# A change to a kernel

A Trainium2 kernel in raw Bass. Each change is traced through the code before it is run; then its result is given, and at the end why.

## The inputs

From the reference program:

~~~python
kernel_name = 'mk_macaron_d1_jaxref_r8_86c20f'
_drawn_inputs = setup_inputs
def setup_inputs(seed: int=0):
    np.random.seed(seed)
    _w = jnp.asarray
    def _L0_attn_setup():
        import jax, jax.numpy as jnp
        import numpy as np
        H = 512
        D = H // 4
        key = jax.random.key(seed)
        k1, k2, k3, k4, k5 = jax.random.split(key, 5)
        x = jax.random.normal(k1, (4, 512, H), dtype=jnp.float32)
        s_in = 1.0 / np.sqrt(H)
        Wqkv = jax.random.normal(k2, (H, 3 * D), dtype=jnp.float32) * s_in
        bqkv = jax.random.normal(k3, (3 * D,), dtype=jnp.float32) * 0.01
        Wo = jax.random.normal(k4, (D, H), dtype=jnp.float32) * (1.0 / np.sqrt(D))
        bo = jax.random.normal(k5, (H,), dtype=jnp.float32) * 0.01
        return {'x': x, 'Wqkv': Wqkv, 'bqkv': bqkv, 'Wo': Wo, 'bo': bo}
    _L0_attn_in = _L0_attn_setup()
    def _L0_ffn_setup():
        import jax, jax.numpy as jnp
        import numpy as np
        DIM = 512
        INTER = 128
        E = 16
        GROUPS = 4
        LIM = 2
        K = 2
        SHARED_INTER = 2 * INTER
        SCALE = 1.0
        key = jax.random.key(seed)
        ks = jax.random.split(key, 16)
        def n(k, shape, s=0.02):
            return jax.random.normal(k, shape, jnp.float32) * s
        return {'x': jax.random.normal(ks[0], (1, 256, DIM), jnp.float32), 'router_w': n(ks[1], (DIM, E)), 'router_b': n(ks[2], (E,)), 'router_bias': n(ks[3], (E,), 1.0), 'ew1': n(ks[4], (E, DIM, INTER)), 'eb1': n(ks[5], (E, INTER)), 'ew2': n(ks[6], (E, DIM, INTER)), 'eb2': n(ks[7], (E, INTER)), 'ew3': n(ks[8], (E, INTER, DIM)), 'eb3': n(ks[9], (E, DIM)), 'sw1': n(ks[10], (DIM, SHARED_INTER)), 'sb1': n(ks[11], (SHARED_INTER,)), 'sw2': n(ks[12], (DIM, SHARED_INTER)), 'sb2': n(ks[13], (SHARED_INTER,)), 'sw3': n(ks[14], (SHARED_INTER, DIM)), 'sb3': n(ks[15], (DIM,))}
    _L0_ffn_in = _L0_ffn_setup()
    _d = {'L0_attn_x': _L0_attn_in['x'], 'L0_attn_Wqkv': _L0_attn_in['Wqkv'], 'L0_attn_bqkv': _L0_attn_in['bqkv'], 'L0_attn_Wo': _L0_attn_in['Wo'], 'L0_attn_bo': _L0_attn_in['bo'], 'L0_ffn_router_w': _L0_ffn_in['router_w'], 'L0_ffn_router_b': _L0_ffn_in['router_b'], 'L0_ffn_router_bias': _L0_ffn_in['router_bias'], 'L0_ffn_ew1': _L0_ffn_in['ew1'], 'L0_ffn_eb1': _L0_ffn_in['eb1'], 'L0_ffn_ew2': _L0_ffn_in['ew2'], 'L0_ffn_eb2': _L0_ffn_in['eb2'], 'L0_ffn_ew3': _L0_ffn_in['ew3'], 'L0_ffn_eb3': _L0_ffn_in['eb3'], 'L0_ffn_sw1': _L0_ffn_in['sw1'], 'L0_ffn_sb1': _L0_ffn_in['sb1'], 'L0_ffn_sw2': _L0_ffn_in['sw2'], 'L0_ffn_sb2': _L0_ffn_in['sb2'], 'L0_ffn_sw3': _L0_ffn_in['sw3'], 'L0_ffn_sb3': _L0_ffn_in['sb3']}
    _x0 = _d['L0_attn_x']
    _d['L0_attn_x'] = jax.random.normal(jax.random.fold_in(jax.random.key(seed), 1), (4, 512, 512), dtype=_x0.dtype)
    del _x0
    return _d
def setup_inputs(seed=0):
    import zlib
    import numpy as np
    out = dict(_drawn_inputs(seed))
    spreads = {}
    factors = {'L0_attn_bqkv': 5.206,
     'L0_attn_bo': 5.815,
     'L0_ffn_router_w': 8.0,
     'L0_ffn_router_b': 198.504,
     'L0_ffn_eb1': 8.0,
     'L0_ffn_eb2': 8.0,
     'L0_ffn_sb1': 33.4,
     'L0_ffn_sb2': 32.104}
    for name, (base, spread) in spreads.items():
        noise = np.random.default_rng([zlib.crc32(name.encode()), seed]).standard_normal(out[name].shape)
        drawn = base * np.exp(spread * noise) if base else spread * noise
        out[name] = jnp.asarray(drawn.astype(out[name].dtype))
    for name, factor in factors.items():
        out[name] = (out[name] * factor).astype(out[name].dtype)
    return out
~~~

## The kernel

This version passes the check below. Parts that the changes do not touch are left out, as marked.

~~~python
import concourse.bass as bass
from concourse import mybir
from contextlib import ExitStack
P = 128
D = 512
KC = D // P
T = 2048
NT = T // P
G = 4
GT = NT // G
GW = GT * P
E = 16
# ... lines 13 to 15 left out
SI = 256
SF = SI // P
# ... lines 18 to 23 left out
WS = 32.0
# ... lines 25 to 43 left out
def macaron_kernel(nc, x_in, keep_in, once_in, rw_in, w12_in, w3_in, sw12_in, sw3_in, wqkv_in, wo_in, bo_in, out):
    F32, F16, BF16, I32, U32 = mybir.dt.float32, mybir.dt.float16, mybir.dt.bfloat16, mybir.dt.int32, mybir.dt.uint32
    ALU, ACT, AX = mybir.AluOpType, mybir.ActivationFunctionType, mybir.AxisListType
    with ExitStack() as ctx:
# ... lines 48 to 55 left out
        sw3 = sb("sw3", [P, SF, 2, D], F16)
        rw = sb("rw", [P, KC, 2, E], F16)
        keep = sb("keep", [P, NKEEP])
        bo = sb("bo", [P, D])
        x = sb("x", [P, NT, D])
        b12 = sb("b12", [P, 2 * FI], BF16)
        b3 = sb("b3", [P, D], BF16)
        tri = sb("tri", [P, P], BF16)
        ones = sb("ones", [P, P], BF16)
        sel_sb3 = sb("sel_sb3", [P, P], BF16)
        sel_bv = sb("sel_bv", [P, P], BF16)
        eoh = sb("eoh", [P, NBP], BF16)
        gates = sb("gates", [P, TOPK, NT])
        EIDS = 3
        eid = sb("eid", [1, NBP + 4], I32)
        gidx = sb("gidx", [P, NBP], U32)
        sidx = sb("sidx", [P, NBP], U32)
        gi = sb("gi", [P, RING], U32)
        si = sb("si", [P, RING], U32)
        st6 = sb("st6", [P, 2, GT, 6])
        mv = sb("mv", [P, 3 * G, GT, 2])
        veps = sb("veps", [P, 3 * G, GT])
        rstd = sb("rstd", [P, 3 * G, GT])
        mhalf = sb("mhalf", [P, GT])
        nmax = sb("nmax", [P, GT])
        rsum = sb("rsum", [P, GT])
        rinv = sb("rinv", [P, GT])
        s16 = sb("s16", [P, 16 * 6])
        xn = sb("xn", [P, 2, D])
        xT = sb("xT", [P, 3, KC, GW])
        shared = sb("shared", [P, 4 * 512])
        work = sb("work", [P, 5888])
        sh_h = shared[:, 0:1024].rearrange("p (f n) -> p f n", f=SF)
        sh_p = [shared[:, 1536:2048].bitcast(F16).rearrange("p (v n) -> p v n", v=2),
                shared[:, 0:512].bitcast(F16).rearrange("p (v n) -> p v n", v=2)]
        xTp = xT[:, :, :, :].rearrange("p s c n -> p (s c n)").bitcast(F16).rearrange("p (s c v n) -> p s c v n", s=3, c=KC, v=2)
        PIECE = 512
# ... lines 93 to 99 stand in the diff
        w3p = w3[:, :].bitcast(F16)
        raw_sw12 = w12[:, 0:KC * 2 * SI].rearrange("p (c n) -> p c n", c=KC)
        raw_sw3 = w12[:, 2048:2048 + SF * D].rearrange("p (f n) -> p f n", f=SF)
        raw_rw = w12[:, 3072:3072 + KC * E].rearrange("p (c n) -> p c n", c=KC)
        sh_u = shared[:, 1024:1536]
        wqkv = work[:, 0:1536].rearrange("p (c n) -> p c n", c=KC)
        wo = work[:, 1536:2048]
        qT, kT = work[:, 2048:2560], work[:, 2560:3072]
        v = work[:, 3072:3584].rearrange("p (t n) -> p t n", t=GT)
        prob = work[:, 3584:4608].rearrange("p (s n) -> p s n", s=2)
        pT = work[:, 4608:5632].rearrange("p (s t n) -> p s t n", s=2, t=GT)
        oT = work[:, 5632:5888].rearrange("p (s n) -> p s n", s=2)
        r32 = [work[:, 5632 + n * TOPK * NT:5632 + (n + 1) * TOPK * NT] for n in range(6)]
        slot_f, r_f, b_f = r32[0:3]
        slot_i, r_i, b_i = (a.bitcast(I32) for a in r32[3:6])
        sh_z = work[:, 4608:5632].rearrange("p (s n) -> p s n", s=2)
        ex1 = xT[:, 1, :, :].rearrange("p c n -> p (c n)")
        ex2 = xT[:, 2, :, :].rearrange("p c n -> p (c n)")
        xg = work[:, 2048:4096].rearrange("p (s n) -> p s n", s=RING)
        xgT = ex1[:, 0:1024].bitcast(F16).rearrange("p (s c v n) -> p s c v n", s=2, c=KC, v=2)
        yo = ex2[:, :].rearrange("p (s n) -> p s n", s=RING)
        e_silu = ex1[:, 1024:1280].rearrange("p (s n) -> p s n", s=2)
        e_h = ex1[:, 1280:1536].rearrange("p (s n) -> p s n", s=2)
        e_hT = ex1[:, 1536:1792].bitcast(F16).rearrange("p (s v n) -> p s v n", s=2, v=2)
        xn_slots = [xn[:, n, :] for n in range(2)] + [work[:, 2048 + n * D:2048 + (n + 1) * D] for n in range(5)]
        ident = keep[:, C_ID:C_ID + P]
        xn_d = [nc.dram_tensor(f"xn_d{l}", [T, D], F32) for l in range(2)]
        y_d = [nc.dram_tensor(f"y_d{l}", [TOPK * T, D], F32) for l in range(2)]
        keep_in_s, once_s, rw_s, x_s = sem("keep_loaded"), sem("once_loaded"), sem("rw_loaded"), [sem(f"x_loaded{g}") for g in range(G)]
        sw12_s, sw3_s, w12_s, w3_s = sem("sw12_loaded"), sem("sw3_loaded"), [sem(f"w12_loaded{n}") for n in range(2)], sem("w3_loaded")
        attw_s, bo_in_s = sem("attn_weights_loaded"), sem("attn_bias_loaded")
        bo_s = sem("attn_bias_added")
        consts_s = sem("consts_ready")
        sb2_s = sem("shared_bias_scaled")
        bn_s = sem("tile_stats_ready")
        mhalf_s = sem("mhalf_ready")
        vstep = sem("vector_step")
# ... lines 137 to 148 left out
        whi_s, wlo_s = sem("weights_high_parts"), sem("weights_low_parts")
# ... lines 150 to 175 left out
        STAT_ORDER = [("f0", g) for g in range(G)] + [("a", 0), ("a", 1), ("a", 2), ("f1", 0), ("a", 3), ("f1", 1), ("f1", 2), ("f1", 3)]
        LN_AT = {(*key, i): GT * n + i for n, key in enumerate(LN_ORDER) for i in range(GT)}
        def before_scores(g):
            return ("f1", g - 1) if 1 <= g < G - 1 else None
        def beside_softmax(g):
            return ("a", g + 1) if g < G - 1 else ("f1", G - 2)
        fills = [("f0", g, i) for g in range(G) for i in range(GT)] + [("a", 0, i) for i in range(GT)]
        for g in range(G):
# ... lines 184 to 187 left out
        fills += [("f1", G - 1, i) for i in range(GT)]
# ... lines 189 to 196 left out
        XT_SLOT = {("f0", g): g % 3 for g in range(G)} | {("a", g): 2 for g in range(G)} | {("f1", g): g % 3 for g in range(G)}
        SPLITS = [(raw_rw, rw[:, :, 0, :], rw[:, :, 1, :])]
        SPLITS += [(raw_sw12[:, c, :], sw12[:, c, 0, :], sw12[:, c, 1, :]) for c in range(KC)]
        SPLITS += [(raw_sw3[:, f, :], sw3[:, f, 0, :], sw3[:, f, 1, :]) for f in range(SF)]
        SMALL = len(SPLITS)
        for n in range(NP):
            width = 2 * FI if n < KC * E * 2 * FI // PIECE else D
            parts = flat[n].bitcast(F16).rearrange("p (e v n) -> p e v n", v=2, n=width)
            SPLITS += [(raw_at[n].rearrange("p (e n) -> p e n", n=width), parts[:, :, 0, :], parts[:, :, 1, :])]
        def weights_ready(eng, n):
            if n == 0:
                eng.wait_ge(rw_s, 16)
            elif n == 1:
                eng.wait_ge(sw12_s, 16)
            elif n == 1 + KC:
                eng.wait_ge(sw3_s, 16)
            elif n == SMALL:
                eng.wait_ge(w12_s[0], 16)
            elif n == SMALL + W12_FIRST:
                eng.wait_ge(w12_s[1], 16)
            elif n == SMALL + KC * E * 2 * FI // PIECE - 2:
                eng.wait_ge(w3_s, 48)
        share = lambda tiles, m: list(tiles)[m * len(tiles) // (2 * SF):(m + 1) * len(tiles) // (2 * SF)]
        SH = lambda l, g: l * G + g
# ... lines 221 to 231 left out
        def _(sp):
# ... lines 233 to 251 left out
            for g in range(2, G):
                sp.dma_start(x[:, g * GT:(g + 1) * GT, :], xv[:, g * GT:(g + 1) * GT, :]).then_inc(x_s[g], 16)
            sp.wait_ge(wlo_s, SMALL)
# ... lines 255 to 270 left out
        def _(pool):
# ... lines 272 to 274 left out
            def shared_part(l, g):
                u = SH(l, g)
                for f in range(SF):
                    pool.wait_ge(shact_s, u * 2 * SF + 2 * f + 2)
                    pool.tensor_tensor(sh_h[:, f, :], sh_h[:, f, :], sh_u, ALU.mult).then_inc(shmul_s, 1)
                    pool.wait_ge(shhi_s, u * SF + f + 1)
                    pool.tensor_tensor(sh_p[f][:, 1, :], sh_h[:, f, :], sh_p[f][:, 0, :], ALU.subtract).then_inc(shlo_s, 1)
                if g == G - 1:
                    first_gathers(l)
                for i in range(GT):
                    t = g * GT + i
                    pool.wait_ge(zc_s, u * GT + i + 1)
                    pool.tensor_tensor(x[:, t, :], x[:, t, :], sh_z[:, i % 2, :], ALU.add).then_inc(zadd_s, 1)
# ... lines 288 to 318 left out
                    scatter(l, b, b % RING)
            def attn_bias(g):
                for i in range(GT):
                    t = g * GT + i
                    pool.wait_ge(xn_s, LN_AT["a", g, i] + 1)
                    pool.tensor_tensor(x[:, t, :], x[:, t, :], bo[:, :], ALU.add).then_inc(bo_s, 1)
            pool.memset(mhalf[:, :], -0.5).then_inc(mhalf_s, 1)
            pool.wait_ge(mhalf_s, 1)
            for n in range(G):
                rsqrt(n)
            for g in range(G):
                shared_part(0, g)
            experts(0)
            pool.wait_ge(bo_in_s, 16)
            rsqrt(STAT_ORDER.index(("a", 0)))
            rsqrt(STAT_ORDER.index(("a", 1)))
            for g in range(G):
                attn_bias(g)
                if g + 2 < G:
                    rsqrt(STAT_ORDER.index(("a", g + 2)))
                rsqrt(STAT_ORDER.index(("f1", g)))
            for g in range(G):
                shared_part(1, g)
            experts(1)
        @block.scalar
        def _(act):
            def copy_T(kind, g, i):
                k = TR_AT[kind, g, i]
                act.wait_ge(tr_s, k + 1)
                if kind == "p":
                    dst = pT[:, i % 2, :, :]
                else:
                    dst = xT[:, XT_SLOT[kind, g], :, i * P:(i + 1) * P]
                if kind in ("f0", "f1"):
                    dst = xTp[:, XT_SLOT[kind, g], :, 0, i * P:(i + 1) * P]
                if kind in ("f0", "f1"):
                    t = g * GT + i
# ... lines 356 to 363 stand in the diff
                    nc.scalar.activation(sh_p[f][:, 0, :], sh_h[:, f, :], ACT.Copy).then_inc(shhi_s, 1)
                for m in range(2 * SF):
                    act.wait_ge(gu_s, u * 2 * SF + m + 1)
                    f = m // 2
                    if m % 2 == 0:
                        if u:
                            act.wait_ge(z_s, u * GT)
                        nc.scalar.activation(sh_h[:, f, :], bank[3][:, :], ACT.Silu, bias=keep[:, C_SB1 + f:C_SB1 + f + 1],
                                             scale=1.0 / WS).then_inc(shact_s, 1)
                    else:
                        if u or f:
                            act.wait_ge(shmul_s, u * SF + f)
                        nc.scalar.activation(sh_u, bank[4][:, :], ACT.Identity, bias=keep[:, C_SB2 + f:C_SB2 + f + 1]).then_inc(shact_s, 1)
                    for tile in share(beside_gate_up, m):
# ... lines 378 to 384 stand in the diff
                    if n >= 2:
                        act.wait_ge(zadd_s, n - 1)
# ... lines 387 to 392 stand in the diff
                    nc.scalar.activation([qT, kT][n], bank[3 + n][:, :], ACT.Identity, bias=keep[:, C_BQKV + n:C_BQKV + n + 1]).then_inc(qkvc_s, 1)
                else:
                    nc.scalar.activation(v, bank[5][:, :].rearrange("p (t n) -> p t n", t=GT), ACT.Copy).then_inc(qkvc_s, 1)
            def exp(g, i):
                act.wait_ge(nmax_s, g * GT + i + 1)
                nc.scalar.activation(prob[:, i % 2, :], bank[3 + i % 2][:, :], ACT.Exp, bias=nmax[:, i:i + 1], scale=SCALE,
                                     accum_out=rsum[:, i:i + 1]).then_inc(exp_s, 1)
            def copy_pv(g, i):
                n = g * GT + i
                act.wait_ge(pv_s, n + 1)
                nc.scalar.activation(oT[:, i % 2, :], bank[6][:, 0:P], ACT.Copy).then_inc(pvc_s, 1)
            def attention(g):
                attn_copies(g, 0)
                attn_copies(g, 1)
                if before_scores(g):
                    copy_T(*before_scores(g), 0)
                    copy_T(*before_scores(g), 1)
                exp(g, 0)
                exp(g, 1)
                if before_scores(g):
                    copy_T(*before_scores(g), 2)
                    copy_T(*before_scores(g), 3)
                attn_copies(g, 2)
                copy_T("p", g, 0)
                for i in range(GT):
                    if i < GT - 1:
                        copy_T(*beside_softmax(g), i)
                        copy_T("p", g, i + 1)
                    copy_pv(g, i)
                    if i + 2 < GT:
                        exp(g, i + 2)
                copy_T(*beside_softmax(g), GT - 1)
            def router_exp(l):
                act.wait_ge(lb_s, l + 1)
                nc.scalar.activation(work[:, 0:NT * E], work[:, 0:NT * E], ACT.Exp).then_inc(ex_s, 1)
            def block_act(l, b, s):
                q = l * NB + b
                act.wait_ge(egu_s, q + 1)
                nc.scalar.activation(e_silu[:, s, :], bank[3 + s][:, 0:FI], ACT.Silu, scale=1.0 / WS).then_inc(esilu_s, 1)
            def block_copy_T(l, b, s):
                act.wait_ge(gT_s, b + (l * NB + 1))
                nc.scalar.activation(xgT[:, s, :, 0, :], bank[s][:, :].rearrange("p (c n) -> p c n", c=KC), ACT.Copy).then_inc(gTc_s, 1)
            def experts(l):
                block_copy_T(l, 0, 0)
                with act.Fori(0, NB - 1, 2) as b:
                    for s in range(2):
# ... lines 439 to 450 stand in the diff
                copy_T("f0", 0, i)
            high_parts(0, 1)
            for i in range(2, GT):
                copy_T("f0", 0, i)
            high_parts(1, SMALL - 1)
# ... lines 456 to 467 stand in the diff
            for g in range(G):
                attention(g)
            shared_part(1, 0, (), [("f1", 3, i) for i in range(GT)])
            router_exp(1)
            for g in range(1, G):
                shared_part(1, g)
            experts(1)
            for t in range(NT):
                act.wait_ge(comb_s, NT + t + 1)
                act.dma_start(out[t * P:(t + 1) * P, :], x[:, t, :]).then_inc(out_s, 16)
            act.wait_ge(out_s, 16 * NT)
        @block.tensor
        def _(pe):
            def bank_free(k):
                if k >= 2:
                    pe.wait_ge(trc_s, k - 1)
                    if lows(k - 2):
                        pe.wait_ge(trlo_s, lows(k - 2))
            def product(o, lhs, rhs, start, stop):
                for l_part, r_part in ((0, 0), (0, 1), (1, 0)):
                    ins = pe.matmul(o, lhs(l_part), rhs(r_part), start=start and l_part + r_part == 0, stop=stop and l_part == 1)
                return ins
            def fill_T(kind, g, i):
                k = TR_AT[kind, g, i]
                pe.wait_ge(xn_s, LN_AT[kind, g, i] + 1)
                bank_free(k)
                for c in range(KC):
                    ins = pe.transpose(bank[k % 2][:, c * P:(c + 1) * P], xn_slots[XN_AT[LN_AT[kind, g, i]]][:, c * P:(c + 1) * P], ident)
                ins.then_inc(tr_s, 1)
            def router(l, g, i):
                kind = f"f{l}"
                t = g * GT + i
                pe.wait_ge(trlo_s, lows(TR_AT[kind, g, i]))
                if t == 0 and l == 0:
                    pe.wait_ge(wlo_s, 1)
                for c in range(KC):
                    ins = product(bank[2][:, t * E:(t + 1) * E], lambda v: xTp[:, XT_SLOT[kind, g], c, v, i * P:(i + 1) * P],
# ... lines 505 to 512 left out
            def flush():
                while waiting:
                    router(*waiting.pop())
            def shared_part(l, g, beside_gate_up=(), beside_down=()):
                u = SH(l, g)
                beside_down = list(beside_down)
                src = xTp[:, XT_SLOT[f"f{l}", g], :, :, :]
                pe.wait_ge(trlo_s, lows(TR_AT[f"f{l}", g, GT - 1]))
                if u == 0:
                    pe.wait_ge(wlo_s, 1 + KC)
                for m in range(2 * SF):
                    if u * 2 * SF + m >= 2:
                        pe.wait_ge(shact_s, u * 2 * SF + m - 1)
                    col = (m // 2) * P + (m % 2) * SI
                    for c in range(KC):
                        ins = product(bank[3 + m % 2][:, :], lambda v: sw12[:, c, v, col:col + P], lambda v: src[:, c, v, :],
                                      c == 0, c == KC - 1)
                    ins.then_inc(gu_s, 1)
                    for tile in share(beside_gate_up, m):
                        fill(*tile)
                def down(i, f):
                    n = u * GT + i
                    o = bank[5 + n % 3][:, :]
                    if f == 0:
                        if n >= 3:
                            pe.wait_ge(zc_s, n - 2)
                        if l and g == 0 and n % 3 == 2:
                            pe.wait_ge(att_s, NT)
                        pe.matmul(o, sel_sb3[:, :], b3[:, :], start=True, stop=False)
                    lhs, rhs = sh_p[f][:, :, i * P:(i + 1) * P], sw3[:, f, :, :]
                    pe.wait_ge(shhi_s, u * SF + f + 1)
                    pe.matmul(o, lhs[:, 0, :], rhs[:, 0, :], start=False, stop=False)
                    pe.matmul(o, lhs[:, 0, :], rhs[:, 1, :], start=False, stop=False)
                    pe.wait_ge(shlo_s, u * SF + f + 1)
                    ins = pe.matmul(o, lhs[:, 1, :], rhs[:, 0, :], start=False, stop=(f == SF - 1))
                    if f == SF - 1:
                        ins.then_inc(z_s, 1)
                        if beside_down:
                            fill(*beside_down.pop(0))
                if u == 0:
                    pe.wait_ge(wlo_s, SMALL)
                    pe.wait_ge(consts_s, 1)
                for i, f in ((0, 0), (1, 0), (2, 0), (0, 1), (1, 1), (2, 1), (3, 0), (3, 1)):
                    down(i, f)
                flush()
# ... lines 558 to 682 left out
            def experts(l):
                pe.wait_ge(index_s, l + 1)
                if l == 0:
                    pe.wait_ge(wlo_s, SMALL + NP)
# ... lines 687 to 696 left out
                ids = experts_of(0, first)
                pe.wait_ge(zc_s, NT * (l + 1))
                step(0, 0, 1, ids[0], None)
                for b in range(1, first):
                    step(b, b % 2, (b + 1) % RING, ids[b], ids[b - 1])
                with pe.Fori(0, (NB - 1) // turn) as n:
                    b = n * turn + first
                    ids = experts_of(b - 1, turn + 1)
                    for u in range(turn):
                        step(b + u, (first + u) % 2, (first + u + 1) % RING, ids[u + 1], ids[u])
                ids = experts_of(NB - 2, 2)
                step(NB - 1, 0, None, ids[1], ids[0])
                block_down(l, NB - 1, 0, ids[1])
            pe.wait_ge(keep_in_s, 16)
            for i in range(GT):
                fill("f0", 0, i)
            flush()
            shared_part(0, 0, [("f0", g, i) for g in (1, 2) for i in range(GT)], [("f0", 3, i) for i in range(GT)])
            shared_part(0, 1)
            prefix(0)
            shared_part(0, 2)
            table(0)
            shared_part(0, 3)
            experts(0)
            for i in range(GT):
                fill("a", 0, i)
            pe.wait_ge(attw_s, 32)
            for g in range(G):
                attention(g)
            shared_part(1, 0, (), [("f1", 3, i) for i in range(GT)])
            shared_part(1, 1)
            prefix(1)
            shared_part(1, 2)
            table(1)
            shared_part(1, 3)
            experts(1)
# ... lines 733 to 741 stand in the diff
            def combine(l, t):
                n = l * NT + t
                ve.wait_ge(yin_s[YIN_AT[n]], yin_count(n))
                y = yin[YIN_AT[n]]
                settle(ve.scalar_tensor_tensor(out=x[:, t, :], in0=y[:, 0, :], scalar=gates[:, 0, t:t + 1],
                                               in1=x[:, t, :], op0=ALU.mult, op1=ALU.add))
                ve.scalar_tensor_tensor(out=x[:, t, :], in0=y[:, 1, :], scalar=gates[:, 1, t:t + 1],
                                        in1=x[:, t, :], op0=ALU.mult, op1=ALU.add).then_inc(comb_s, 1)
            def low_part(kind, g, i):
                k = TR_AT[kind, g, i]
                ve.wait_ge(trc_s, k + 1)
                to = xTp[:, XT_SLOT[kind, g], :, :, i * P:(i + 1) * P]
                ve.tensor_tensor(to[:, :, 1, :], bank[k % 2][:, :].rearrange("p (c n) -> p c n", c=KC), to[:, :, 0, :],
                                 ALU.subtract).then_inc(trlo_s, 1)
            def low_parts(first, n):
                for j in range(first, first + n):
                    weights_ready(ve, j)
                    ve.wait_ge(whi_s, j + 1)
                    w, high, low = SPLITS[j]
                    ve.scalar_tensor_tensor(out=low, in0=w, scalar=WS, in1=high, op0=ALU.mult, op1=ALU.subtract).then_inc(wlo_s, 1)
            def tile_stats(kind, g, i):
                if kind == "f0":
                    ve.wait_ge(x_s[g], 16)
                elif kind == "a":
                    ve.wait_ge(comb_s, g * GT + i + 1)
                else:
                    ve.wait_ge(att_s, g * GT + i + 1)
                ve.bn_stats(st6[:, kind == "a", i, :], x[:, g * GT + i, :]).then_inc(bn_s, 1)
            def group_stats(kind, g):
                n = STAT_ORDER.index((kind, g))
                ve.wait_ge(bn_s, (n + 1) * GT)
                for i in range(GT):
                    ins = ve.bn_aggr(mv[:, n, i, :], st6[:, kind == "a", i, :])
                settle(ins)
                ve.tensor_scalar(veps[:, n, :], mv[:, n, :, 1], EPS, None, ALU.add).then_inc(var_s, 1)
            def stats(kind, g):
# ... lines 778 to 790 left out
            def attention(g):
# ... lines 792 to 803 left out
                def combine_ahead(tiles):
                    if g + 2 < G:
# ... lines 806 to 808 left out
                before, beside = before_scores(g), beside_softmax(g)
# ... lines 810 to 813 left out
                if before:
                    low_part(*before, 0)
                    low_part(*before, 1)
                row_max(0)
                row_max(1)
                if before:
                    normalize(*before, 2)
                    normalize(*before, 3)
                    low_part(*before, 2)
                    low_part(*before, 3)
                normalize(*beside, 0)
                combine_ahead([GT - 1])
                if g + 2 < G:
                    group_stats("a", g + 2)
                for i in range(GT):
                    if i + 2 < GT:
                        row_max(i + 2)
                    if i + 1 < GT:
                        normalize(*beside, i + 1)
                    if beside[0] != "a" and i < GT - 1:
                        low_part(*beside, i)
                    if i:
                        add(i - 1)
                        tile_stats("f1", g, i - 1)
                if beside[0] != "a":
                    low_part(*beside, GT - 1)
                add(GT - 1)
                tile_stats("f1", g, GT - 1)
                group_stats("f1", g)
            def first_max(out, vals, tmp, red, rev, shape):
                n = shape[-1]
                settle(ve.tensor_reduce(red, vals, AX.X, ALU.max))
                settle(ve.tensor_tensor(tmp, vals, red.unsqueeze(2).to_broadcast(shape), ALU.is_equal))
                settle(ve.tensor_tensor(tmp, tmp, rev, ALU.mult))
                settle(ve.tensor_reduce(red, tmp, AX.X, ALU.max))
                settle(ve.tensor_tensor(out, tmp, red.unsqueeze(2).to_broadcast(shape), ALU.is_equal))
            NE = NT * E
            A = [work[:, n * NE:(n + 1) * NE] for n in range(8)]
            te = lambda a: a.rearrange("p (t e) -> p t e", e=E)
            S3 = [P, NT, E]
            def route_choose(l):
                lg, tmp, sc, ms = A[0], A[1], A[2], A[3]
                oh = [A[4], A[5]]
                red = s16[:, 0:16]
                gm, gk, gt_, g1 = (A[6][:, 64 * n:64 * n + 64].rearrange("p (t j) -> p t j", j=EG) for n in range(4))
                ve.wait_ge(logit_s, (l + 1) * NT)
                settle(ve.scalar_tensor_tensor(out=te(lg), in0=te(bank[2][:, 0:NE]), scalar=1.0 / WS,
                                               in1=kc(C_RB, E).unsqueeze(1).to_broadcast(S3), op0=ALU.mult, op1=ALU.add))
                settle(ve.tensor_reduce(red, te(lg), AX.X, ALU.max))
                ve.tensor_tensor(te(lg), te(lg), red.unsqueeze(2).to_broadcast(S3), ALU.subtract).then_inc(lb_s, 1)
                ve.wait_ge(ex_s, l + 1)
                settle(ve.tensor_reduce(red, te(lg), AX.X, ALU.add))
                settle(ve.reciprocal(red, red))
                settle(ve.tensor_tensor(te(sc), te(lg), red.unsqueeze(2).to_broadcast(S3), ALU.mult))
                settle(ve.tensor_tensor(te(sc), te(sc), kc(C_RBIAS, E).unsqueeze(1).to_broadcast(S3), ALU.add))
                sh4 = [P, NT, EG]
                rev4 = kc(C_REV4, EG).unsqueeze(1).to_broadcast(sh4)
                settle(ve.tensor_reduce(gm.rearrange("p t j -> p (t j)"), sc.rearrange("p (a b) -> p a b", b=E // EG), AX.X, ALU.max))
                first_max(g1, gm, gt_, red, rev4, sh4)
                settle(ve.tensor_copy(gk, g1))
                settle(ve.scalar_tensor_tensor(out=gm, in0=g1, scalar=LOW, in1=gm, op0=ALU.mult, op1=ALU.add))
                first_max(g1, gm, gt_, red, rev4, sh4)
                settle(ve.tensor_tensor(gk, gk, g1, ALU.add))
                settle(ve.tensor_scalar(gk, gk, -1.0, -LOW, ALU.add, ALU.mult))
                s64 = [P, NT * EG, E // EG]
                settle(ve.tensor_tensor(ms.rearrange("p (a b) -> p a b", b=E // EG), sc.rearrange("p (a b) -> p a b", b=E // EG),
                                        gk.rearrange("p t j -> p (t j)").unsqueeze(2).to_broadcast(s64), ALU.add))
                rev16 = kc(C_REV16, E).unsqueeze(1).to_broadcast(S3)
                for k in range(TOPK):
                    first_max(te(oh[k]), te(ms), te(tmp), red, rev16, S3)
                    settle(ve.tensor_tensor(tmp, oh[k], sc, ALU.mult))
                    settle(ve.tensor_reduce(red, te(tmp), AX.X, ALU.add))
                    if k == 0:
                        settle(ve.scalar_tensor_tensor(out=ms, in0=oh[0], scalar=LOW, in1=ms, op0=ALU.mult, op1=ALU.add))
                    settle(ve.tensor_scalar(gates[:, k, :], red, 0.5 / (WS * WS), None, ALU.mult))
                chosen = work[:, 4480:4608].bitcast(BF16)
                ve.tensor_tensor(chosen, oh[0], oh[1], ALU.add).then_inc(chosen_s, 1)
            def route_slots(l):
                oh = [A[4], A[5]]
                tot = [work[:, 6 * NE + n * 384:6 * NE + (n + 1) * 384].rearrange("p (t e) -> p t e", e=E) for n in range(2)]
                PAD = 8
                cnt, nblk, start, tmp16, end = (s16[:, 16 * n:16 * n + 16] for n in range(1, 6))
                cmp = A[0].rearrange("p (a b) -> p a b", b=16)
                slot = te(A[1])
                ve.wait_ge(prefix_s, l + 1)
                ve.memset(tot[0][:, 0:PAD, :], 0.0)
                ve.memset(tot[1][:, 0:PAD, :], 0.0)
                settle(ve.tensor_copy(tot[0][:, PAD:, :], te(bank[1][:, 0:NE])))
                for n, d in enumerate((1, 2, 4, 8)):
                    a, b = tot[n % 2], tot[1 - n % 2]
                    settle(ve.tensor_tensor(b[:, PAD:, :], a[:, PAD:, :], a[:, PAD - d:PAD + NT - d, :], ALU.add))
# ... lines 905 to 1001 left out
            low_parts(0, 1)
            low_part("f0", 0, 2)
            low_part("f0", 0, 3)
            ve.tensor_scalar(kc(C_SB2, SF), kc(C_SB2, SF), WS, None, ALU.mult).then_inc(sb2_s, 1)
            low_parts(1, KC)
# ... lines 1007 to 1009 left out
            stats("f0", 2)
            low_part("f0", 1, 0)
            low_part("f0", 1, 1)
            for i in range(GT):
                normalize("f0", 2, i)
            low_part("f0", 1, 2)
            low_part("f0", 1, 3)
            once = lambda c, n: work[:, c:c + n]
            ve.wait_ge(once_s, 16)
            ve.wait_ge(keep_in_s, 16)
            ve.tensor_copy(tri[:, :], once(S_TRI, P))
            ve.tensor_copy(sel_sb3[:, :], once(S_SELS, P))
            ve.tensor_copy(sel_bv[:, :], once(S_SELV, P))
            settle(ve.memset(ones[:, :], 1.0))
            raw = once(S_B12, 2 * FI + D)
            NR = 2 * FI + D
            hi = work[:, 4608:4608 + NR // 2].bitcast(BF16)
            mid = work[:, 5120:5120 + NR // 2].bitcast(BF16)
            acc = work[:, 1280:1280 + NR]
            settle(ve.tensor_copy(hi, raw))
            settle(ve.tensor_tensor(raw, raw, hi, ALU.subtract))
            settle(ve.tensor_copy(mid, raw))
            settle(ve.tensor_tensor(raw, raw, mid, ALU.subtract))
            for m, c in ((C_MASK, slice(0, 2 * FI)), (C_MASK3, slice(2 * FI, NR))):
                m = [keep[:, m + n:m + n + 1] for n in range(3)]
                settle(ve.tensor_scalar(acc[:, c], hi[:, c], m[0], None, ALU.mult))
                settle(ve.scalar_tensor_tensor(out=acc[:, c], in0=mid[:, c], scalar=m[1], in1=acc[:, c], op0=ALU.mult, op1=ALU.add))
                settle(ve.scalar_tensor_tensor(out=acc[:, c], in0=raw[:, c], scalar=m[2], in1=acc[:, c], op0=ALU.mult, op1=ALU.add))
            settle(ve.tensor_copy(b12[:, :], acc[:, 0:2 * FI]))
            ve.tensor_copy(b3[:, :], acc[:, 2 * FI:NR]).then_inc(consts_s, 1)
            low_parts(1 + KC, SF)
            stats("f0", 3)
            for i in range(GT):
                low_part("f0", 2, i)
            for i in range(GT):
                normalize("f0", 3, i)
            for i in range(GT):
# ... lines 1047 to 1058 stand in the diff
                tile_stats("a", 0, i)
            group_stats("a", 0)
            for i in range(GT):
                normalize("a", 0, i)
            for i in range(GT):
                combine(0, GT + i)
                tile_stats("a", 1, i)
            group_stats("a", 1)
            for g in range(G):
                attention(g)
            for i in range(GT):
                normalize("f1", G - 1, i)
                if i:
                    low_part("f1", G - 1, i - 1)
            low_part("f1", G - 1, GT - 1)
            route_choose(1)
            route_slots(1)
            route_index(1)
            experts(1)
            for t in range(NT):
                combine(1, t)
def kernel(**inputs):
    import numpy as np
    import concourse.bacc as bacc
    from concourse.bass_utils import run_bass_kernel_spmd
    a = {k.removeprefix("L0_"): np.asarray(v, dtype=None) for k, v in inputs.items()}
    f32 = np.float32
    keep = np.zeros((P, NKEEP), f32)
    p = np.arange(P)
    keep[:, C_ID:C_ID + P] = np.eye(P, dtype=f32)
    keep[:, C_R:C_R + P] = np.arange(P)
    keep[:, C_B:C_B + NBP] = np.arange(NBP)
    keep[:, C_REV16:C_REV16 + 16] = 16 - np.arange(16)
    keep[:, C_REV4:C_REV4 + 4] = 4 - np.arange(4)
    keep[:, C_THR:C_THR + 16] = P * np.arange(16)
    keep[:, C_TK:C_TK + 32] = 1 + np.arange(32)
    keep[:, C_P] = p
# ... lines 1096 to 1099 left out
    for n in range(3):
        keep[:, C_MASK + n] = (part == n) * np.where(p < 3 * E, WS, 1)
        keep[:, C_MASK3 + n] = (part == n) * WS * WS
    keep[:, C_SB1:C_SB1 + 2] = a["ffn_sb1"].reshape(SF, P).T
    keep[:, C_SB2:C_SB2 + 2] = a["ffn_sb2"].reshape(SF, P).T
# ... lines 1105 to 1138 left out
    return r.results[0]["out"].reshape(G, GW, D)
~~~

## The check

Each version is built for the chip and then run in the instruction-level simulator with its race detector on. The run must end, and the outputs must be finite and agree with the reference within bounds. A version can fail by a data race, a semaphore race, a deadlock, NaN or inf, wrong values, a read of memory that it has not written, or a refusal by the build. The simulator fills memory that was never written with NaN and refuses most reads of bytes that still belong to an earlier tile.

## Change 1, to the kernel above

~~~diff
--- before.py
+++ after.py
@@ -93,7 +93,7 @@
         flat = [w12[:, n * PIECE:(n + 1) * PIECE] for n in range(KC * E * 2 * FI // PIECE)]
         flat += [w3[:, n * PIECE:(n + 1) * PIECE] for n in range(E * D // PIECE)]
         NP = len(flat)
-        PIECES_1, PIECES_2 = 16, 16
+        CUTS = [0, 20, 40, NP]
         W12_FIRST = 16
         raw_at = flat[2:] + [xn[:, n, :] for n in range(2)]
         w12p = w12[:, :].bitcast(F16).rearrange("p (c m) -> p c m", c=KC)
@@ -356,8 +356,9 @@
                     slot = XN_AT[LN_AT[kind, g, i]]
                     act.dma_start(xn_d[int(kind[1])][t * P:(t + 1) * P, :], xn_slots[slot]).then_inc(xn_out[slot], 16)
                 nc.scalar.activation(dst, bank[k % 2][:, :].rearrange("p (c n) -> p c n", c=KC), ACT.Copy).then_inc(trc_s, 1)
-            def shared_part(l, g, beside_gate_up=(), beside_down=()):
+            def shared_part(l, g, beside_gate_up=(), beside_down=(), pieces=()):
                 u = SH(l, g)
+                spread = lambda q: [high_piece(SMALL + j) for j in list(pieces)[q * len(pieces) // 8:(q + 1) * len(pieces) // 8]]
                 beside_down = list(beside_down)
                 def high_part(f):
                     act.wait_ge(shmul_s, u * SF + f + 1)
@@ -378,7 +379,10 @@
                         copy_T(*tile)
                     if m == 2:
                         high_part(0)
+                    if m < 2 * SF - 1:
+                        spread(m)
                 high_part(1)
+                spread(2 * SF - 1)
                 for i in range(GT):
                     n = u * GT + i
                     act.wait_ge(z_s, n + 1)
@@ -387,6 +391,7 @@
                     nc.scalar.activation(sh_z[:, i % 2, :], bank[5 + n % 3][:, :], ACT.Copy, scale=0.5 / (WS * WS)).then_inc(zc_s, 1)
                     if beside_down:
                         copy_T(*beside_down.pop(0))
+                    spread(2 * SF + i)
             def attn_copies(g, n):
                 act.wait_ge(qkv_s, 3 * g + n + 1)
                 if n < 2:
@@ -439,12 +444,14 @@
                         block_act(l, b + s, s)
                         block_copy_T(l, b + (s + 1), 1 - s)
                 block_act(l, NB - 1, 0)
+            def high_piece(j):
+                weights_ready(act, j)
+                if j >= SMALL + 2:
+                    act.wait_ge(wlo_s, j - 1)
+                nc.scalar.activation(SPLITS[j][1], SPLITS[j][0], ACT.Copy, scale=WS).then_inc(whi_s, 1)
             def high_parts(first, n):
                 for j in range(first, first + n):
-                    weights_ready(act, j)
-                    if j >= SMALL + 2:
-                        act.wait_ge(wlo_s, j - 1)
-                    nc.scalar.activation(SPLITS[j][1], SPLITS[j][0], ACT.Copy, scale=WS).then_inc(whi_s, 1)
+                    high_piece(j)
             act.dma_start(keep[:, :], keep_in).then_inc(keep_in_s, 16)
             act.wait_ge(keep_in_s, 16)
             for i in range(2):
@@ -456,12 +463,8 @@
             act.wait_ge(sb2_s, 1)
             shared_part(0, 0, [("f0", g, i) for g in (1, 2) for i in range(GT)], [("f0", 3, i) for i in range(GT)])
             router_exp(0)
-            shared_part(0, 1)
-            high_parts(SMALL, PIECES_1)
-            shared_part(0, 2)
-            high_parts(SMALL + PIECES_1, PIECES_2)
-            shared_part(0, 3)
-            high_parts(SMALL + PIECES_1 + PIECES_2, NP - PIECES_1 - PIECES_2)
+            for g in range(1, G):
+                shared_part(0, g, pieces=range(CUTS[g - 1], CUTS[g]))
             experts(0)
             for i in range(GT):
                 copy_T("a", 0, i)
@@ -733,9 +736,12 @@
         @block.vector
         def _(ve):
             steps = [0]
+            beside = []
             def settle(ins):
                 steps[0] += 1
                 ins.then_inc(vstep, 1)
+                if beside and steps[0] % 3 < 2:
+                    low_parts(beside.pop(0), 1)
                 ve.wait_ge(vstep, steps[0])
             def kc(c, n):
                 return keep[:, c:c + n]
@@ -1047,12 +1053,14 @@
                 low_part("f0", 3, i)
             for s in range(2, len(xn_slots)):
                 ve.wait_ge(xn_out[s], 16 * stores_from(s, range(NT)))
+            beside += range(SMALL + CUTS[0], SMALL + CUTS[1])
             route_choose(0)
-            low_parts(SMALL, PIECES_1)
+            assert not beside
+            beside += range(SMALL + CUTS[1], SMALL + CUTS[2])
             route_slots(0)
-            low_parts(SMALL + PIECES_1, PIECES_2)
+            assert not beside
             route_index(0)
-            low_parts(SMALL + PIECES_1 + PIECES_2, NP - PIECES_1 - PIECES_2)
+            low_parts(SMALL + CUTS[2], NP - CUTS[2])
             experts(0)
             for i in range(GT):
                 combine(0, i)
~~~

### Trace

1. The diff, in order.
 - `PIECES_1, PIECES_2 = 16, 16` becomes `CUTS = [0, 20, 40, NP]`. Only piece indices change.
 - Scalar `shared_part` gains `pieces` and `spread(q)`, which issues `high_piece(SMALL + j)`. This touches `SPLITS`, `whi_s` and `wlo_s`.
 - `spread` is called after m = 0, 1, 2, then after `high_part(1)`, then after each of the four down tiles.
 - `high_piece` is factored out of `high_parts`, with the same waits.
 - The scalar main sequence drops three `high_parts` calls and gives `pieces` to `shared_part(0, 1..3)`.
 - Vector `settle` may issue `low_parts(beside.pop(0), 1)` between the increment of `vstep` and its wait.
 - The vector main sequence fills `beside` before `route_choose(0)` and `route_slots(0)`, asserts that it is empty afterwards, and runs `low_parts(SMALL + CUTS[2], ...)` after `route_index(0)`.

2. Constants. `SPLITS` begins with 1 router entry, KC = 4 entries of sw12 and SF = 2 of sw3, so SMALL = 7. From the input shapes FI is 128, so the w12 pieces number 4·16·256/512 = 32 and the w3 pieces 16·512/512 = 16. NP = 48 and CUTS = [0, 20, 40, 48].

3. Does `spread` cover each piece once, in order? The slice is `[q*len//8:(q+1)*len//8]` for q = 0..7. For 20 pieces the edges are 0, 2, 5, 7, 10, 12, 15, 17, 20. The calls use q = 0, 1, 2 (`m < 3`), then q = 3 (`spread(2 * SF - 1)`), then q = 4..7 (`2 * SF + i`). Group 3 has 8 pieces, one for each q. The scalar order is therefore j = 7..26, 27..46, 47..54, ascending, so `whi_s >= j + 1` still means that piece j is done. An empty `pieces` gives an empty slice for `shared_part(0, 0)` and for layer 1. This part closes.

4. Are the operands legal and the names bound? `high_piece` keeps the old activation on the scalar engine with SBUF operands. It is defined after `shared_part` in the same function but called only later, so the closure finds it. In the vector `attention`, `before, beside = ...` makes a local `beside` that does not touch the outer list. The outer list is empty by then unless an assert fired.

5. Are there enough `settle` calls in `route_choose(0)` to drain 20 entries? The count is lg and red: 2; sum, reciprocal, product, bias: 4; gm reduce: 1; first_max: 5; gk copy and mask: 2; first_max: 5; add, scale, ms: 3; k = 0: 5 + 2 + 1 + 1 = 9; k = 1: 8. The total is 39. The test `steps[0] % 3 < 2` passes on two of every three, so 26 pops are available for 20 entries. The first assert holds. The second assert depends on the rest of `route_slots`, which lies in lines left out, and stays undecided.

6. Does the interleaved `low_parts` wait on something that vector must itself release? On vector, `beside` holds 7..26 when `route_choose(0)` begins. Its start is `ve.wait_ge(logit_s, NT)`, then `settle(...)` for lg, then `settle(...)` for red, and only then the subtract with `.then_inc(lb_s, 1)`. Call the counts of those two settles N and N + 1. Their residues mod 3 are (0,1), (1,2) or (2,0). Each pair contains a residue below 2, so at least one of the two settles pops, whatever N is. The first pop is j = 7: `low_parts(7, 1)` runs `weights_ready(ve, 7)`, which waits `w12_s[0]`, then `ve.wait_ge(whi_s, 8)`.

7. Who raises `whi_s` to 8? The scalar sequence runs `high_parts(0, 1)` and `high_parts(1, SMALL - 1)`, which brings `whi_s` to 7. Then it runs `shared_part(0, 0, ...)` with no pieces, then `router_exp(0)`, then `shared_part(0, g, pieces=...)` for g = 1. The eighth increment is `high_piece(7)`, issued from `spread(0)` in `shared_part(0, 1)`. That stands after `router_exp(0)`.

8. What holds `router_exp(0)`? Its first line is `act.wait_ge(lb_s, l + 1)`, so `lb_s >= 1`. The printed increment of `lb_s` is the subtract in `route_choose`, which vector issues after the two settles of step 6. Vector waits for `whi_s` = 8 before that subtract. Scalar waits for `lb_s` = 1 before the instruction that makes `whi_s` 8. Each wait stands in its engine's own instruction stream ahead of the increment the other needs.

9. Could another engine break the ring? `whi_s` is incremented in the printed code only by the high-part activation, and the Trainium skill's architecture page describes each engine as having its own instruction stream and meeting the others only through semaphores. A wait in a stream therefore holds everything behind it, and no later instruction of scalar or vector overtakes it. The vector's `logit_s` wait can be met: the tensor engine's routers are all flushed by the end of `shared_part(0, 0)` and need only low parts already issued. The stall is thus really reached at the pop.

10. How did the earlier order avoid it? There `low_parts(SMALL, PIECES_1)` followed all of `route_choose(0)`, so `lb_s` was incremented first, scalar passed `router_exp(0)` and produced the pieces. The change moves the first low piece ahead of that increment.

11. The remaining places, briefly. `high_piece(j)` for j ≥ 9 waits `wlo_s >= j - 1`, a lag of two pieces. Beside the later settles this would pair with vector's ascending pops. The final 8 low parts after `route_index(0)` pair with scalar group 3. The popped instruction writes only the low halves of weight pieces, away from the routing scratch in `work`, so the gap before `vstep` is waited on adds no printed overlap.

12. Weighing. The second assert is undecided because its lines are left out. The ring of steps 6 to 8 is certain for every residue of the step count and does not depend on timing. The expected outcome is that the run stops with vector waiting for `whi_s` 8 and scalar waiting for `lb_s` 1, in layer 0's routing: a deadlock.

Verdict before the run: it deadlocks (chance of passing: 3 in 100).

### Result

The version deadlocked.

~~~text
DeadlockException: Deadlock detected!
simulate(): machine quiescent with 65 timeline(s) still parked — deadlock:
  core 0 I-167: parked on SemWait { wait: SyncWait { sync_type: semaphore, id: 134, ant_name: Some("shared_act_done"), wait_mode: sem_ge_imm, wait_value: Some(6), wait_reg: None }, receive_overhead_ns: 35 }
  core 0 I-1792: parked on SemWait { wait: SyncWait { sync_type: semaphore, id: 134, ant_name: Some("shared_act_done"), wait_mode: sem_ge_imm, wait_value: Some(5), wait_reg: None }, receive_overhead_ns: 29 }
[cut]
~~~

## Trying a fix

Steps 6 to 8 found this ring. `shared_act_done` stands at 4, so the tensor engine parks for 5 (u = 1, m = 2) and Pool for 6; the other lines are cut. The repair must queue pieces only after `lb_s` rises; behind `ex_s`, the overlap stays.

~~~diff
--- before.py
+++ after.py
@@ -869,4 +869,6 @@
                 ve.tensor_tensor(te(lg), te(lg), red.unsqueeze(2).to_broadcast(S3), ALU.subtract).then_inc(lb_s, 1)
                 ve.wait_ge(ex_s, l + 1)
+                if l == 0:
+                    beside.extend(range(SMALL + CUTS[0], SMALL + CUTS[1]))
                 settle(ve.tensor_reduce(red, te(lg), AX.X, ALU.add))
                 settle(ve.reciprocal(red, red))
@@ -1054,5 +1056,4 @@
             for s in range(2, len(xn_slots)):
                 ve.wait_ge(xn_out[s], 16 * stores_from(s, range(NT)))
-            beside += range(SMALL + CUTS[0], SMALL + CUTS[1])
             route_choose(0)
             assert not beside
~~~

The first pop now follows both the `lb_s` increment and the exponential, so scalar can reach `high_piece(7)`. Of 39 settles 37 remain, and any 37 in a row give at least 24 pops for 20 pieces. The main risk is what the ring hid: the partly left-out `route_slots` needs enough settles for 20 more pieces and no wait on later tensor work, and pieces 16 and 30 use their loads earlier. That likely holds. Chance of passing: 80 in 100.

The patched version passed the check.

The run confirms that the ring is gone and that both asserts hold; it was not run on a chip, and no run isolates the wait for `ex_s`. The patch cures the fault, giving up the pop chances at the first two settles. "The repair must queue pieces only after `lb_s` rises" is too strong: by the printed lines, issuing `high_piece` for 7 and 8 before `router_exp(0)` would also break the ring.

## Why change 1 failed

A wait inside a helper belongs to every place that calls the helper, so it may stand ahead of a signal only if its producer does not need that signal. The rule comes from the code and from the Trainium skill's architecture page: engines run their own instruction streams and meet only at semaphores. Before the change, no weight piece was waited for inside `route_choose(0)`. A chip would hang too (not run); the skill's hang guide lists unsatisfiable waits as a cause.

The trace in hindsight. Steps 6 to 8 decided it, and they hold. The printed part of the message names no engine; its two values fit scalar never entering `shared_part(0, 1)`.

Step 5's open doubt about the second assert, which rested on left-out lines, is settled: the patched version keeps that assert and its fill, and the build and run went through.

To carry over. When waiting work is slipped into a helper called throughout a routine, check at each call that can run it, the first above all, that its producer does not stand behind a signal the routine has yet to give.
